# A change to a kernel

A Trainium2 kernel in raw Bass. Each change is traced through the code before it is run; then its result is given, and at the end why.

## The inputs

From the reference program:

~~~python
kernel_name = 'mk_prb_d2_jaxref_r8_d4d57d'
~~~

The reference program's inputs, by name, type and shape:

~~~text
L0_attn_X: float32 [8, 256, 128]
L0_attn_ln_g: float32 [128]
L0_attn_ln_b: float32 [128]
L0_attn_W_up1: float32 [256, 128]
L0_attn_conv_w: float32 [256, 1, 4]
L0_attn_conv_b: float32 [256]
L0_attn_W_ll: float32 [288, 256]
L0_attn_b_ll: float32 [288]
L0_attn_A_log: float32 [256, 16]
L0_attn_W_up2: float32 [256, 128]
L0_attn_W_down: float32 [128, 256]
L0_attn_b_down: float32 [128]
L0_ffn_Wr: float32 [128, 8]
L0_ffn_W1: float32 [8, 128, 512]
L0_ffn_b1: float32 [8, 512]
L0_ffn_W2: float32 [8, 512, 128]
L0_ffn_b2: float32 [8, 128]
L1_attn_Wq: float32 [8, 16, 16]
L1_attn_Wk: float32 [8, 16, 16]
L1_attn_Wv: float32 [8, 16, 16]
L1_attn_W1: float32 [128, 128]
L1_attn_W2: float32 [128, 128]
L1_attn_gn_w: float32 [128]
L1_attn_gn_b: float32 [128]
L1_ffn_Wr: float32 [128, 16]
L1_ffn_br: float32 [16]
L1_ffn_W1: float32 [16, 128, 512]
L1_ffn_b1: float32 [16, 512]
L1_ffn_W2: float32 [16, 512, 128]
L1_ffn_b2: float32 [16, 128]
~~~

## The kernel

This version passes the check below. Parts that the changes do not touch are left out, as marked.

~~~python
from contextlib import ExitStack
import concourse.bass as bass
from concourse import mybir
F32 = mybir.dt.float32
BF16 = mybir.dt.bfloat16
I32 = mybir.dt.int32
U32 = mybir.dt.uint32
ALU = mybir.AluOpType
ACT = mybir.ActivationFunctionType
AX = mybir.AxisListType
P = 128
NB, L = 8, 256
T = NB * L
NT = T // P
CH = 512
# ... lines 16 to 19 left out
HID = 512
HC = HID // P
E0, KTOP = 8, (T * 2) // 8
E1 = 16
# ... lines 24 to 27 left out
HEADS, HD = 8, 16
SC = 384
EPS = 1e-5
ROW1 = P + 2
ROW = P + E0
PB = HID + P
ROUNDS = 16
class Chain:
# ... lines 36 to 42 left out
    def more(self, ins):
# ... lines 44 to 52 left out
def layer_pair(nc, x, cf, mask_d, bits_i, bits_f, cols, conv_t, w_up1, w_up2, w_ll, a_log, a_log_t, w_down,
               wr0, w1_0, w2_0, b2_0, wq, wk, wv, wg, wo, wr1, br1, w1_1, w2_1, b_1, out):
    ctx = ExitStack()
    with ctx:
        def sb(name, shape, dt=F32):
            return ctx.enter_context(nc.sbuf_tensor(name, shape, dt))
        def sem(name):
            return ctx.enter_context(nc.semaphore(name))
        bank = [ctx.enter_context(nc.psum_tensor(f"bank{i}", [P, 512], F32)) for i in range(8)]
# ... lines 62 to 64 left out
        xnT = sb("xnT", [P, T])
        hbuf = sb("hbuf", [P, 2, HC, CH])
# ... lines 67 to 69 left out
        xm = sb("xm", [P, NH2, T])
        gate = sb("gate", [P, NH2, T])
# ... lines 72 to 101 left out
        NCOL = cols.shape[1]
        colv = sb("colv", [P, NCOL])
# ... lines 104 to 114 left out
        sc = sb("sc", [P, NT, E1])
# ... lines 116 to 136 left out
        zf = zbuf[:, :, :, :].rearrange("p a b l -> p (a b l)")
# ... lines 138 to 144 left out
        xmf = xm[:, :, :].rearrange("p h t -> p (h t)")
        xg = xmf[:, 0:4 * 4 * ROW].rearrange("p (a q r) -> p a q r", a=4, q=4)
        xgT = xmf[:, 4096 - 1024:4096].rearrange("p (a s) -> p a s", a=2)
        hot = gate[:, 0, :].bitcast(BF16).rearrange("p (a t r) -> p a t r", a=2, t=NT)
        ye = gate[:, 1, 0:1024].rearrange("p (a q d) -> p a q d", a=2, q=4)
        rows = nc.dram_tensor("token_rows", [T, ROW], F32, kind="Internal").ap()
        moe = nc.dram_tensor("expert_sums", [T, P], F32, kind="Internal").ap()
        latef = delta[:, :, :].rearrange("p h t -> p (h t)")
# ... lines 153 to 161 stand in the diff
        w2r = arena[:, :].rearrange("p (e c d) -> p e c d", e=E1, c=HC)
        w1f = w1b[:, :, :].rearrange("p a h -> p (a h)")
        w2f = w2b[:, :, :, :].rearrange("p a c d -> p (a c d)")
        xs = xnT[:, 0:8 * ROW1].rearrange("p (k r) -> p k r", k=8)
        ys = w1f[:, 4 * P:8 * P].rearrange("p (k d) -> p k d", k=4)
        xsT = sb("xsT", [P, 2, P])
        hs = hbuf[:, 0, :, :].rearrange("p (a b) t -> p a (b t)", a=2)[:, :, 0:HID]
# ... lines 169 to 175 stand in the diff
        b2p = zbuf[0:3, 0:2, :, :].rearrange("p a b l -> p (a b l)").bitcast(BF16).rearrange("p (e d) -> p e d", e=E1)
        inc8 = sb("inc8", [P, 1, E1], I32)
        ekf = sb("ekf", [P, SLOTT])
        mkb = sb("mkb", [P, NT, E1], BF16)
        slot = sb("slot", [P, 2, NT], I32)
        eidx = sb("eidx", [P, SLOTT], I32)
# ... lines 182 to 193 stand in the diff
                 "ld_x0 ld_x1 ld_x2 ld_x3 ld_i ld_r ld_s sum_ready norm_ready norm_root shift_ready norm2_ready ld_c ld_w ld_late pe_done dve_done wconv_ready act_link dve_link pool_link "
                 "ps_ready ps_free psd_ready psd_free ab_ready ab_free dw_ready cbc_ready p_ready q_ready p_free "
                 "y_free xcur_ready rest_ready w_less_1 sp_ps sp_free pro_x pro_xe pro_bt pro_bte bd_ready csp_hi csp_r csp_mid csp_r2 csp_lo "
                 "cb_ready m_ready m_evac yg_ready dn_ready dn_evac "
                 "u_ready h_ready d_ready w1_in0 w1_in1 w2_in0 w2_in1 layer0 rows_x gates_ready rows_g moe_zero hot_ready cp_ready id_ready "
                 "xg_in0 xg_in1 xg_in2 xg_in3 xg_ps xg_sb ye_ready added moe_in0 moe_in1 moe_in2 moe_in3 "
# ... lines 200 to 206 stand in the diff
            for s in range(E0 + 3):
                for lag, f in stages:
# ... lines 209 to 214 stand in the diff
                    k = t - lag
                    if not isinstance(k, int) or 0 <= k < SLOTT:
                        f(k, (u - lag) % 8)
            for t in range(8):
                step(t, t)
            with eng.Fori(0, SLOTT // 8 - 1) as i:
                for u in range(8):
                    step(i * 8 + (8 + u), u)
# ... lines 223 to 228 left out
        def _(dve):
# ... lines 230 to 242 left out
            def normalize(dst, source, nth, q):
# ... lines 244 to 249 left out
                dve.sem_inc(S["norm_ready"], 1)
            def normalize_by(q):
# ... lines 252 to 254 left out
                V.scalar_tensor_tensor(out=bn[:, t, 11], in0=bn[:, t, 6], scalar=-1.0, in1=bn[:, t, 10],
                                       op0=ALU.mult, op1=ALU.mult).then_inc(S["shift_ready"], 1)
# ... lines 257 to 269 left out
            dve.sem_inc(S["dve_done"], 2)
# ... lines 271 to 276 left out
            def softmax_scale(E, nth):
                s = sc[:, :, 0:E]
                dve.wait_ge(S["sm_exp"], nth)
                link(V.tensor_reduce(sm[:, 1, :], s, AX.X, ALU.add))
                link(V.reciprocal(sm[:, 2, :], sm[:, 1, :]))
                link(V.tensor_tensor(s, s, bc(sm[:, 2, :], E), ALU.mult))
# ... lines 283 to 291 left out
            with dve.Fori(0, ROUNDS // 4) as j:
                link.loop(j, 28)
                for r in range(4):
# ... lines 295 to 299 left out
                    dve.sem_inc(S["cnt_in"], 1)
# ... lines 301 to 310 left out
            dve.sem_inc(S["cnt_in"], 1)
# ... lines 312 to 314 left out
            dve.sem_inc(S["cnt_in"], 1)
# ... lines 316 to 323 left out
            def rounded(c):
                dve.wait_ge(S["exp_r"], c + 1)
                V.tensor_scalar(rests[c], exps[c], 1.0, -1.0, ALU.add, ALU.add).then_inc(S["w_less_1"], 1)
# ... lines 327 to 345 left out
            dve.sem_inc(S["cnt_in"], 1)
            link(V.tensor_tensor(gts[:, :, :], choice, s0, ALU.mult))
            dve.sem_inc(S["gates_ready"], 1)
# ... lines 349 to 388 left out
            def mult(b, s):
# ... lines 390 to 397 left out
            def finish(b, par):
# ... lines 399 to 405 left out
                dve.sem_inc(S["y_free"], 1)
                V.tensor_tensor(yg[:, par, :, :], yg[:, par, :, :], gate[:, :, bass.ds(b * L, L)], ALU.mult).then_inc(S["yg_ready"], 1)
# ... lines 408 to 431 left out
            dve.sem_inc(S["dve_done"], 1)
            for q in range(4):
                dve.wait_ge(S["pe_done"], q + 2)
                t = acc[:, 4 * q:4 * q + 4, :].rearrange("p t d -> p (t d)")
                V.tensor_tensor(t, t, bank[q % 2][:, :], ALU.add).then_inc(S["dve_done"], 1)
            def one_hot(e):
                if e > 1:
                    dve.wait_ge(S["cp_ready"], e - 1)
                V.tensor_tensor(hot[:, e % 2, :, :], iota_p[:, None, :].broadcast_to([P, NT, P]),
                                place[:, :, e:e + 1].broadcast_to([P, NT, P]), ALU.is_equal).then_inc(S["hot_ready"], 1)
# ... lines 442 to 446 left out
            def gated(e):
# ... lines 448 to 453 left out
                V.tensor_tensor(y, y, xg[:, e % 4, :, P + e:P + e + 1].broadcast_to([P, 4, P]), ALU.mult).then_inc(S["ye_ready"], 1)
            expert_steps(((0, one_hot), (0, indices), (3, gated)))
            dve.sem_inc(S["layer0"], 1)
            def layer0_sum(q):
                dve.wait_ge(S[f"moe_in{q}"], 16)
                link(V.tensor_tensor(acc[:, 4 * q:4 * q + 4, :], acc[:, 4 * q:4 * q + 4, :], xn[:, 4 * q:4 * q + 4, :], ALU.add))
# ... lines 460 to 462 left out
                    norm_stats(acc, 2, q)
                if q:
                    normalize(xn, acc, 2, q - 1)
# ... lines 466 to 472 stand in the diff
            pre = [zs[:, 1536 + 256 * w:1792 + 256 * w].rearrange("p (t e) -> p t e", t=NT) for w in range(2)]
            ek = selb[:, :, :].rearrange("p n m -> p (n m)").bitcast(F32)[:, 0:SLOTT * E1].rearrange("p (k e) -> p k e", e=E1)
            within = bank[5][:, 0:NT * E1].rearrange("p (t e) -> p t e", t=NT)
            total = bank[5][:, NT * E1:2 * NT * E1].rearrange("p (t e) -> p t e", t=NT)
            def best(half):
                for t in range(8 * half, 8 * half + 8):
                    link.more(V.max(mx8[:, t, :], sc[:, t, :]))
                dve.wait_ge(S["dve_link"], link.n)
            def best_index(half):
                for t in range(8 * half, 8 * half + 8):
                    link.more(V.max_index(ix8[:, t, :], mx8[:, t, :], sc[:, t, :]))
                dve.wait_ge(S["dve_link"], link.n)
            def chosen(w):
                link(V.tensor_copy(ixf[:, w, :], ix8[:, :, w]))
                link(V.tensor_tensor(oh[w], iota_e[:, None, :].broadcast_to([P, NT, E1]),
                                     ixf[:, w, :, None].broadcast_to([P, NT, E1]), ALU.is_equal))
            def either():
# ... lines 490 to 496 stand in the diff
                link(V.tensor_copy(pre[1 - cur][:, 0:d, :], pre[cur][:, 0:d, :]))
                link(V.tensor_tensor(pre[1 - cur][:, d:NT, :], pre[cur][:, d:NT, :], pre[cur][:, 0:NT - d, :], ALU.add))
            ti = inc8[:, 0, :]
            def tiles():
                link(V.tensor_tensor(esm[:, 0, :], pre[0][:, NT - 1, :], total[:, NT - 1, :], ALU.add))
                link(V.tensor_scalar(ti, esm[:, 0, :], float(P - 1), None, ALU.add))
                link(V.tensor_scalar(ti, ti, 7, None, ALU.logical_shift_right))
                link(V.tensor_copy(esm[:, 1, :], ti))
                link(V.memset(esm[:, 2, :], 1.0))
            def tile_sums():
                link(V.tensor_tensor_scan(esm[:, 3, :], esm[:, 2, :], esm[:, 1, :], 0.0, ALU.mult, ALU.add))
                link(V.tensor_tensor(esm[:, 4, :], esm[:, 3, :], esm[:, 1, :], ALU.subtract))
                link(V.tensor_scalar(esm[:, 4, :], esm[:, 4, :], float(P), None, ALU.mult))
            def slot_numbers():
                link(V.tensor_tensor(pre[0], pre[0], within, ALU.add))
                link(V.tensor_tensor(pre[0], pre[0], esm[:, 4, None, :].broadcast_to([P, NT, E1]), ALU.add))
            def slots(w):
                link(V.tensor_tensor(oh[w], oh[w], pre[0], ALU.mult))
                link(V.tensor_reduce(ixf[:, w, :], oh[w], AX.X, ALU.add))
                link(V.tensor_copy(slot[:, w, :], ixf[:, w, :]))
            def tile_experts():
                link(V.tensor_tensor(ek, iota_k[:, :, None].broadcast_to([P, SLOTT, E1]),
                                     esm[:, 3, None, :].broadcast_to([P, SLOTT, E1]), ALU.is_ge))
            def tile_experts2():
# ... lines 521 to 576 stand in the diff
                rt = hbuf[:, 1, 2 + q % 2, :]
                dve.wait_ge(S["gate_sb"], q + 1)
                link.more(V.tensor_scalar(oT[:, o], oT[:, o], colv[:, C_GB:C_GB + 1], None, ALU.add))
                dve.wait_ge(S["groot"], q + 1)
                link(V.reciprocal(rt, rt))
                link(V.tensor_tensor(rt, bank[q][:, :], rt, ALU.mult))
# ... lines 583 to 589 stand in the diff
                dve.wait_ge(S["hT_ps"], k + 1)
                if later(k, 2):
                    dve.wait_ge(S["y_ps"], k - 1)
                V.tensor_copy(hT[:, u % 2, :], bank[2 + u % 2][:, :]).then_inc(S["hT_sb"], 1)
            def y_out(k, u):
# ... lines 595 to 597 left out
                V.tensor_scalar(ys[:, u % 4, :], bank[6 + u % 2][:, 0:P], xs[:, u, P + 1:P + 2], None, ALU.mult).then_inc(S["y_sb"], 1)
            slot_steps(dve, ((2, h_out), (LAG, y_out)))
        @block.sync
        def _(sp):
            xv = x.rearrange("(t p) d -> p t d", p=P)
            for q in range(4):
                sp.dma_start(acc[:, 4 * q:4 * q + 4, :], xv[:, 4 * q:4 * q + 4, :]).then_inc(S[f"ld_x{q}"], 16)
            sp.dma_start(ident[:, :], cf[:, 0:P]).then_inc(S["ld_i"], 16)
            sp.dma_start(wr0s[:, :], wr0).then_inc(S["ld_r"], 16)
            for dst, src in ((bis[:, :, :, :], bits_i), (bfs[:, :, :, :], bits_f)):
                sp.dma_start(dst, src).then_inc(S["ld_s"], 16)
            for dst, src in ((colv[:, :], cols), (cfs[:, :], cf[:, P:P + 514]),
                             (abar[:, 0:4, :, :].rearrange("p a b l -> p (a b l)"), cf[:, P + 514:])):
                sp.dma_start(dst, src).then_inc(S["ld_c"], 16)
            for k in range(K):
                sp.dma_start(convb[:, k, :], conv_t[k, :].partition_broadcast(P)).then_inc(S["ld_w"], 16)
            for dst, src in ((wup1, w_up1), (wup2, w_up2),
# ... lines 615 to 618 left out
                sp.dma_start(dst, src).then_inc(S["ld_w"], 16)
            def weights1(e):
                if e > 1:
                    sp.wait_ge(S["u_ready"], (e - 1) * HC)
                sp.dma_start(w1b[:, e % 2, :], w1_0[e, :, :]).then_inc(S[f"w1_in{e % 2}"], 16)
            def weights2(e):
                if e > 1:
                    sp.wait_ge(S["ye_ready"], e - 1)
                for dst, src in ((w2b[:, e % 2, :, :].rearrange("p c d -> p (c d)"), w2_0[e, :, :]),
                                 (b2b[:, e % 2, :], b2_0[e, :].partition_broadcast(P))):
                    sp.dma_start(dst, src).then_inc(S[f"w2_in{e % 2}"], 16)
# ... lines 630 to 632 left out
            sp.wait_ge(S["norm_ready"], 4)
            sp.dma_start(rows.rearrange("(t p) r -> p t r", p=P)[:, :, 0:P], xn[:, :, :]).then_inc(S["rows_x"], 16)
            sp.wait_ge(S["gates_ready"], 1)
            sp.dma_start(rows.rearrange("(t p) r -> p t r", p=P)[:, :, P:ROW], gts[:, :, :]).then_inc(S["rows_g"], 16)
            sp.wait_ge(S["dve_done"], 7)
# ... lines 638 to 643 stand in the diff
                sp.dma_start(w2r[:, e, :, :].rearrange("p e c d -> p e (c d)"),
                             w2_1.rearrange("e p h -> p e h")[:, e, :]).then_inc(S["ld_w1"], 16)
# ... lines 646 to 652 left out
            sp.wait_ge(S["added"], 64 * E0)
# ... lines 654 to 656 left out
            sp.wait_ge(S["layer0"], 1)
            sp.dma_start(bias1, b_1).then_inc(S["ld_b"], 16)
            sp.wait_ge(S["b_split"], 1)
            sp.wait_ge(S["gv_ready"], 4)
            for part, src in enumerate((bhi, bmid, blo)):
                sp.dma_start(b1p[part:part + 1, :, :], src[:, 0:HID]).then_inc(S["ld_bp"], 16)
                sp.dma_start(b2p[part:part + 1, :, :], src[:, HID:PB]).then_inc(S["ld_bp"], 16)
            sp.wait_ge(S["scattered"], 33 * 16)
            sp.wait_ge(S["gate_ps"], 4)
            def load(k, u):
                if not isinstance(k, int):
                    sp.wait_ge(S["added1"], k * 16 - 112)
                sp.dma_start(xs[:, u, :], xd[bass.ds(k * P, P), :]).then_inc(S[f"xs_in{u}"], 16)
            for u in range(8):
                load(u, u)
            for q in range(4):
                sp.wait_ge(S["dve_done"], 17 + q)
# ... lines 674 to 678 left out
            sp.wait_ge(S["added1"], SLOTT * 16)
            sp.wait_ge(S["sum_out"], 64)
        @block.tensor
        def _(pe):
# ... lines 683 to 689 left out
            for q in range(5):
                if q < 4:
                    transpose_norm(xn, 0, 0, (q,))
                if q:
                    pe.wait_ge(S["ps_free"], q)
# ... lines 695 to 698 left out
            m.then_inc(S["pe_done"], 1)
# ... lines 700 to 707 left out
            pe.wait_ge(S["ps_free"], 8)
# ... lines 709 to 746 left out
            def pro1(b, par):
                pe.wait_ge(S["xcur_ready"], b + 1)
                if not (isinstance(b, int) and b == 0):
                    pe.wait_ge(S["m_evac"], b)
                    pe.wait_ge(S["pro_bte"], b)
                    pe.wait_ge(S["dn_evac"], b - 1) if not (isinstance(b, int) and b == 1) else None
# ... lines 753 to 760 left out
            def pro2(b, par):
                pe.wait_ge(S["pro_xe"], b + 1)
                pe.sem_inc(S["pe_past"], 1)
# ... lines 764 to 777 left out
            def y_sum(b, s):
# ... lines 779 to 782 left out
                pe.matmul(Y[:, h * L:(h + 1) * L], ident[:, :], zb[:, s % 8, 0, :], start=(s == 0), stop=(s == 15),
                          skip_group_check=True).then_inc(S["p_free"], 1)
# ... lines 785 to 789 left out
            def main(b, par, more):
                first = isinstance(b, int) and b == 0
                pe.wait_ge(S["csp_lo"], b + 1)
                for s in range(16):
# ... lines 794 to 800 left out
                    pe.matmul(o[:, :, P:L], xT[:, par, 1, h * P:(h + 1) * P], bd[:, par, 1, 2 * n2:2 * n2 + 2, 0:P],
                              start=False, stop=True, skip_group_check=True).then_inc(S["dw_ready"], 1)
# ... lines 803 to 840 left out
            for q in range(4):
                pe.wait_ge(S["dve_done"], 3 if q < 2 else 2 + q)
# ... lines 843 to 845 left out
                m.then_inc(S["pe_done"], 1)
# ... lines 847 to 862 left out
            def up0(e):
                pe.wait_ge(S[f"w1_in{e % 2}"], 16 * (e // 2 + 1))
                pe.wait_ge(S["xg_sb"], e + 1)
                for c in range(HC):
                    if e:
                        pe.wait_ge(S["h_ready"], (e - 1) * HC + c + 1)
                    else:
                        pe.wait_ge(S["dve_done"], 7)
                    pe.matmul(bank[c][:, :], w1b[:, e % 2, c * P:(c + 1) * P], xgT[:, e % 2, :], start=True, stop=True
                              ).then_inc(S["u_ready"], 1)
            def down0(e):
# ... lines 874 to 877 left out
                for q in range(4):
                    for c in range(HC):
                        m = pe.matmul(bank[4 + e % 2][:, q * P:(q + 1) * P], hbuf[:, e % 2, c, q * P:(q + 1) * P],
# ... lines 881 to 950 stand in the diff
                if q > 1:
                    pe.wait_ge(S["groot"], q - 1)
                pe.matmul(bank[4 + q % 2][:, :], average, hbuf[:, 1, q % 2, :], start=True, stop=True).then_inc(S["gv_ready"], 1)
            gate_in(0)
            gate_in(1)
            for q in range(4):
                pe.matmul(bank[q][:, :], centre, retT[:, q * CH:(q + 1) * CH], start=True, stop=True).then_inc(S["gc_ready"], 1)
# ... lines 958 to 961 left out
            for q in range(4):
                pe.wait_ge(S["dve_done"], 13 + q)
# ... lines 964 to 966 left out
                m.then_inc(S["pe_done"], 1)
            pe.wait_ge(S["dve_done"], 20)
# ... lines 969 to 980 left out
            def up(k, u):
# ... lines 982 to 985 left out
                pe.sem_inc(S["pe_past"], 1)
# ... lines 987 to 996 left out
            def down(k, u):
# ... lines 998 to 1001 left out
                pe.sem_inc(S["pe_past"], 1)
# ... lines 1003 to 1009 left out
        def _(act):
# ... lines 1011 to 1014 left out
            def turned_out(q, first):
                act.wait_ge(S["ps_ready"], first + q + 1)
                nc.scalar.activation(xnT[:, q * CH:(q + 1) * CH], bank[q][:, :], ACT.Copy).then_inc(S["ps_free"], 1)
            def turned2_out(q):
                act.wait_ge(S["ps_ready"], 4 + q + 1)
                nc.scalar.activation(z2p[:, 2 * q:2 * q + 2, K - 1:K - 1 + L], bank[Z2_BANK[q]][:, :].rearrange("p (b l) -> p b l", b=2),
                                     ACT.Identity, scale=colv[:, C_LNG:C_LNG + 1], bias=colv[:, C_LNB:C_LNB + 1]
                                     ).then_inc(S["ps_free"], 1)
# ... lines 1023 to 1039 left out
            act.wait_ge(S["ld_c"], 48)
# ... lines 1041 to 1043 left out
            nc.scalar.activation(sc[:, :, 0:E0], sc[:, :, 0:E0], ACT.Exp).then_inc(S["sm_exp"], 1)
# ... lines 1045 to 1051 left out
            with act.Fori(0, NC) as j:
                for q in range(4):
                    h = q % 2
                    act.wait_ge(S["psd_ready"], j * 4 + q + 1)
                    act.sem_inc(S["act_past"], 1)
                    if q < 2:
                        nc.scalar.activation(xm[:, h, bass.ts(j, CH)], bank[q][:, :], ACT.Silu,
                                             bias=colv[:, C_CB + h:C_CB + h + 1]).then_inc(S["psd_free"], 1)
                    else:
                        nc.scalar.activation(gate[:, h, bass.ts(j, CH)], bank[q][:, :], ACT.Silu).then_inc(S["psd_free"], 1)
            for c in range(9):
# ... lines 1063 to 1066 left out
                if c:
                    act.wait_ge(S["abs_r"], c)
                    nc.scalar.activation(exps[c - 1], exps[c - 1], ACT.Exp, scale=-1.0).then_inc(S["exp_r"], 1)
            def pro_a(b, par):
# ... lines 1071 to 1075 left out
                nc.scalar.activation(xT[:, par, :, :].rearrange("p c d -> p (c d)"), bank[6][:, :], ACT.Copy).then_inc(S["ee"], 1)
# ... lines 1077 to 1081 left out
                nc.scalar.activation(csp[0:N, par, :], ccur[:, par, :], ACT.Copy).then_inc(S["pro_xe"], 1)
                act.wait_ge(S["pro_xe"], b + 1)
                act.sem_inc(S["csp_hi"], 1)
            def pro_b(b, par):
# ... lines 1086 to 1091 left out
                nc.scalar.activation(csp[32:32 + N, par, :], cres[:, 0, :], ACT.Copy).then_inc(S["csp_mid"], 1)
                act.wait_ge(S["csp_r2"], b + 1)
                nc.scalar.activation(csp[64:64 + N, par, :], cres[:, 1, :], ACT.Copy).then_inc(S["csp_lo"], 1)
# ... lines 1095 to 1101 left out
            def down_a(b, par):
                act.wait_ge(S["dn_ready"], b + 3)
                act.sem_inc(S["act_past"], 1)
                nc.scalar.activation(ymt[:, bass.ds(b * L, L)], bank[6][:, 0:L], ACT.Identity,
                                     bias=colv[:, C_DN:C_DN + 1]).then_inc(S["dn_evac"], 1)
            def main(b, par, more):
                for s in range(16):
                    n2, h = s // 2, s % 2
                    act.wait_ge(S["ab_free"], b * 16 + s + 1)
                    act.sem_inc(S["act_past"], 1)
                    for r in range(2):
                        n = 2 * n2 + r
                        m = nc.scalar.activation(abar[:, s % 8, r, :], delta[:, h, bass.ds(b * L, L)], ACT.Exp,
                                                 scale=negs[:, h, n:n + 1])
# ... lines 1116 to 1142 left out
            def gelus(e):
                if e > 1:
                    act.wait_ge(S["d_ready"], e - 1)
                for c in range(HC):
                    act.wait_ge(S["u_ready"], e * HC + c + 1)
                    k = C_B10 + e * HC + c
                    nc.scalar.activation(hbuf[:, e % 2, c, :], bank[c][:, :], ACT.Gelu, bias=colv[:, k:k + 1]
                                         ).then_inc(S["h_ready"], 1)
            def rows_out(e):
# ... lines 1152 to 1154 left out
                nc.scalar.activation(xgT[:, e % 2, :], bank[6][:, :], ACT.Copy).then_inc(S["xg_sb"], 1)
            expert_steps(((2, gelus), (1, rows_out)))
            for q in range(4):
# ... lines 1158 to 1200 stand in the diff
            def square(q):
                act.wait_ge(S["gc_ready"], q + 1)
                if q > 1:
                    act.wait_ge(S["gv_ready"], q - 1)
                nc.scalar.activation(hbuf[:, 1, q % 2, :], bank[q][:, :], ACT.Square).then_inc(S["gsq_ready"], 1)
            def root(q):
                act.wait_ge(S["gv_ready"], q + 1)
                if q > 1:
                    act.wait_ge(S["dve_done"], 11 + q)
                nc.scalar.activation(hbuf[:, 1, 2 + q % 2, :], bank[4 + q % 2][:, :], ACT.Sqrt, bias=colv[:, C_EPS:C_EPS + 1]
                                     ).then_inc(S["groot"], 1)
# ... lines 1212 to 1217 left out
            def x_out(k, u):
# ... lines 1219 to 1221 left out
                nc.scalar.activation(xsT[:, u % 2, :], bank[4 + u % 2][:, 0:P], ACT.Copy).then_inc(S["xT_sb"], 1)
# ... lines 1223 to 1226 left out
                nc.scalar.activation(hs[:, u % 2, :], bank[u % 2][:, :], ACT.Relu).then_inc(S["h_sb"], 1)
            slot_steps(act, ((0, x_out), (1, relu)))
        @block.gpsimd
# ... lines 1230 to 1237 stand in the diff
            blank = bd[:, 0, 0, :, :].rearrange("p n t -> p (n t)")
            link(nc.gpsimd.memset(blank[:, 0:ROW1], 0.0))
            link(nc.gpsimd.memset(blank[:, P:P + 1].bitcast(I32), T))
            nc.gpsimd.dma_start(xd.rearrange("(p k) d -> p k d", p=P), blank[:, None, 0:ROW1].broadcast_to([P, SLOTT, ROW1])
                                ).then_inc(S["scattered"], 16)
            nc.gpsimd.dma_start(moe.rearrange("(p k) d -> p k d", p=P), blank[:, None, 0:P].broadcast_to([P, NT, P])
                                ).then_inc(S["moe_zero"], 16)
            pool.wait_ge(S["ld_w"], 10 * 16)
# ... lines 1246 to 1251 stand in the diff
            pool.wait_ge(S["scattered"], 16)
            pool.wait_ge(S["moe_zero"], 16)
            def pro_x(b, par):
                if not (isinstance(b, int) and b < 2):
                    pool.wait_ge(S["pro_x"], b - 1)
                pool.sem_inc(S["pool_past"], 1)
                nc.gpsimd.tensor_copy(xcur[:, par, :, :], xm[:, :, bass.ds(b * L, L)]).then_inc(S["xcur_ready"], 1)
            def pro_c(b, par):
# ... lines 1260 to 1265 left out
                nc.gpsimd.tensor_tensor(cb[:, par, :], ccur[:, par, :], bcur[:, par, :], ALU.mult).then_inc(S["cb_ready"], 1)
            def pro_m(b, par):
                pool.wait_ge(S["csp_mid"], b + 1)
                pool.sem_inc(S["pool_past"], 1)
# ... lines 1270 to 1324 left out
            def add(e):
# ... lines 1326 to 1328 left out
                for q in range(4):
                    nc.gpsimd.indirect_dma_start(
                        out=moe, out_offset=bass.IndirectOffsetOnAxis(ap=idx[:, 4 * e + q:4 * e + q + 1], axis=0),
# ... lines 1332 to 1340 stand in the diff
            link(nc.gpsimd.tensor_copy(bhi, bias1))
            link(nc.gpsimd.tensor_tensor(bres, bias1, bhi, ALU.subtract))
            link(nc.gpsimd.tensor_copy(bmid, bres))
            link(nc.gpsimd.tensor_tensor(bres, bres, bmid, ALU.subtract))
            link(nc.gpsimd.tensor_copy(blo, bres))
            pool.sem_inc(S["b_split"], 1)
# ... lines 1347 to 1354 left out
            def add1(k, u):
# ... lines 1356 to 1358 left out
                pool.sem_inc(S["pool_past"], 1)
# ... lines 1360 to 1365 left out
def kernel(**inputs):
# ... lines 1367 to 1385 left out
    average = (head @ head.T / HD).astype(f)
# ... lines 1387 to 1422 left out
    ins = {k: nc.dram_tensor(f"in_{k}", v.shape, mybir.dt.from_np(v.dtype), kind="ExternalInput").ap()
# ... lines 1424 to 1428 left out
~~~

## The check

Each version is built for the chip and then run in the instruction-level simulator with its race detector on. The run must end, and the outputs must be finite and agree with the reference within bounds. A version can fail by a data race, a semaphore race, a deadlock, NaN or inf, wrong values, a read of memory that it has not written, or a refusal by the build. The simulator fills memory that was never written with NaN and refuses most reads of bytes that still belong to an earlier tile. The race detector takes semaphore waits and drains, with what follows from them, as order. Queue order serves between TensorE's matmuls and transposes, except in the row-tile case below; on another engine it does not order a compute instruction's write after an earlier compute instruction's read, whatever the distance. It also counts as data races, when nothing orders them, two engines on one PSUM bank and 32-partition quadrant, reads included; two matmuls from different row tiles of one tiling mode into one bank and quadrant; and two Pool instructions in which different Q7 cores both read or both write the same 16 partitions, the cores being counted from each operand's start partition. A wait on an engine's compute instruction covers its earlier compute instructions. Most reads of SBUF or PSUM bytes last written under another tensor's name are refused, padding included.

## Change 1, to the kernel above

~~~diff
--- before.py
+++ after.py
@@ -153,9 +153,11 @@
         maskd = latef[:, 0:HEADS * SC].rearrange("p (h c) -> p h c", h=HEADS)
         centre = latef[:, HEADS * SC:HEADS * SC + P]
         average = latef[:, HEADS * SC + P:HEADS * SC + 2 * P]
+        qdec = latef[:, HEADS * SC + 2 * P:HEADS * SC + 3 * P]
         zs = z2p[:, :, :].rearrange("p b l -> p (b l)")
         wqs, wks, wvs, wgs, wos = (zs[:, k * P:(k + 1) * P] for k in (0, 1, 2, 4, 5))
         wr1s = zs[:, 3 * P:3 * P + E1]
+        wkvr = zs[:, P:3 * P + E1]
         wvr = zs[:, 2 * P:3 * P + E1]
         br1s = zs[:, 6 * P:6 * P + E1]
         w1r = bd[:, :, :, :, :].rearrange("p a c n t -> p (a c n t)")[:, 0:E1 * HID].rearrange("p (e h) -> p e h", e=E1)
@@ -169,7 +171,7 @@
         hT = hbuf[:, 1, :, :].rearrange("p (a b) t -> p a (b t)", a=2)[:, :, 0:HID]
         bias1 = w2f[0:E1, 0:PB]
         bhi = w2f[0:E1, PB:PB + PB // 2].bitcast(BF16)
-        bres = latef[0:E1, HEADS * SC + 2 * P:HEADS * SC + 2 * P + PB]
+        bres = latef[0:E1, HEADS * SC + 3 * P:HEADS * SC + 3 * P + PB]
         bmid = bcur[:, :, :].rearrange("n a l -> n (a l)")[:, 0:PB // 2].bitcast(BF16)
         blo = ccur[:, :, :].rearrange("n a l -> n (a l)")[:, 0:PB // 2].bitcast(BF16)
         b1p = delta[0:3, :, :].rearrange("p h t -> p (h t)").bitcast(BF16).rearrange("p (e h) -> p e h", e=E1)
@@ -182,12 +184,15 @@
         esm = sb("esm", [P, 5, E1])
         xd = nc.dram_tensor("slots_in", [SLOTS, ROW1], F32, kind="Internal").ap()
         kT = w1f[:, 0:2 * L].rearrange("p (a l) -> p a l", a=2)
-        qm = xm[:, :, :].rearrange("p a (h l) -> p a h l", h=HEADS)
-        vmf = [zf, gate[:, 0, :]]
-        vm = [v.rearrange("p (t h d) -> p t h d", t=2, h=HEADS) for v in vmf]
-        pbuf = hbuf[:, 1, :, 0:SC]
-        vtok = gate[:, 1, :].rearrange("p (t d) -> p t d", t=NT)
-        oT = gate[:, 1, :]
+        qm = xm[:, 0, 0:4 * L].rearrange("p (a r l) -> p a r l", a=2, r=2)
+        qd = xm[:, 0, 4 * L:5 * L].rearrange("p (a l) -> p a l", a=2)
+        ktok = xm[:, 1, 0:NB * P].rearrange("p (b d) -> p b d", b=NB)
+        smat = xm[:, 1, NB * P:2 * NB * P].rearrange("p (b d) -> p b d", b=NB)
+        vmf = gate[:, :, :].rearrange("p h t -> p (h t)")
+        vm4 = vmf.rearrange("p (t j q d) -> p t j q d", t=NT, j=4, q=4)
+        pm = [f.rearrange("p (j r c n) -> p j r c n", j=4, r=2, c=2) for f in (hbuf[:, 1, :, :].rearrange("p c t -> p (c t)"), zf)]
+        parity = sb("parity", [P, 4])
+        oT = xm[:, 1, :]
         retT = hbuf[:, 0, :, :].rearrange("p c t -> p (c t)")
         C_LNG, C_LNB, C_CB, C_BD, C_BB, C_BC, C_DN, C_B10, C_GW, C_GB, C_EPS, C_HEAD = 0, 1, 2, 4, 6, 7, 8, 9, 41, 42, 43, 44
         names = ("act_past pe_past pool_past "
@@ -200,7 +205,7 @@
                  "ee abs_r exp_r sm_exp ln_r cnt_in cnt_out "
                  "ld_w1 ld_b ld_bp b_split scattered xs_in0 xs_in1 xs_in2 xs_in3 xs_in4 xs_in5 xs_in6 xs_in7 xT_ps xT_sb h_ps h_sb hT_ps hT_sb y_ps y_sb "
                  "sum_out added1 "
-                 "qk_ps qk_sb s_ready pm_ready pm_free r_free vm_zero gc_ready gsq_ready gv_ready groot gate_ps gate_sb").split()
+                 "kv_ps kv_sb parity_ready kd_ready st_ps st_sb qk_ps qk_sb qd_sb s_ready pm_ready r_ps r_free vm_zero gc_ready gsq_ready gv_ready groot gate_ps gate_sb").split()
         S = {n: sem(n) for n in names}
         block = ctx.enter_context(nc.Block())
         def expert_steps(stages):
@@ -209,6 +214,7 @@
                     if 0 <= s - lag < E0:
                         f(s - lag)
         Z2_BANK = (4, 5, 6, 1)
+        KV_BANK = (4, 5, 6, 7, 0, 1, 2, 3)
         def slot_steps(eng, stages):
             def step(t, u):
                 for lag, f in stages:
@@ -466,7 +472,7 @@
             link(V.tensor_scalar(xnw[:, :, P].bitcast(I32), iota_e, float(P), own_p, ALU.mult, ALU.add))
             dve.sem_inc(S["dve_done"], 1)
             dve.wait_ge(S["act_link"], 6)
-            dve.wait_ge(S["ld_late"], 8 * 16)
+            dve.wait_ge(S["ld_late"], 16 * 16)
             link(V.tensor_tensor(sc[:, :, :], sc[:, :, :], br1s[:, None, :].broadcast_to([P, NT, E1]), ALU.add))
             softmax_less_max(E1, "act_link", 6, sc[:, :, :], "smax1")
             oh = [zs[:, 1024 + 256 * w:1280 + 256 * w].rearrange("p (t e) -> p t e", t=NT) for w in range(2)]
@@ -490,7 +496,7 @@
                 link(V.tensor_tensor(mkb[:, :, :], oh[0], oh[1], ALU.add))
                 dve.sem_inc(S["dve_done"], 1)
             def before():
-                dve.wait_ge(S["pe_done"], 12)
+                dve.wait_ge(S["pe_done"], 6)
                 link(V.memset(pre[0][:, 0:1, :], 0.0))
                 link(V.tensor_copy(pre[0][:, 1:NT, :], total[:, 0:NT - 1, :]))
             def double(cur, d):
@@ -521,56 +527,41 @@
                 link(V.tensor_reduce(ekf[:, :], ek, AX.X, ALU.add))
                 link(V.tensor_scalar(eidx[:, :], ekf[:, :], float(E1 - 1), None, ALU.min))
                 dve.sem_inc(S["dve_done"], 1)
-            def route(b, h):
-                if b == 0:
-                    if h == 1:
-                        softmax_scale(E1, 2)
-                    if h in (3, 4):
-                        best(h - 3)
-                    if h in (5, 6):
-                        best_index(h - 5)
-                    if h == 7:
-                        chosen(0)
-                if b == 1:
-                    if h == 0:
-                        chosen(1)
-                    if h == 1:
-                        either()
-                    if h == 5:
-                        before()
-                    if h == 6:
-                        double(0, 1)
-                    if h == 7:
-                        double(1, 2)
-                if b == 2:
-                    if h == 0:
-                        double(0, 4)
-                    if h == 1:
-                        double(1, 8)
-                    if h == 2:
-                        tiles()
-                    if h == 3:
-                        tile_sums()
-                    if h == 4:
-                        slot_numbers()
-                    if h in (5, 6):
-                        slots(h - 5)
-                    if h == 7:
-                        dve.sem_inc(S["dve_done"], 1)
-                        tile_experts()
-                if b == 3 and h == 0:
-                    tile_experts2()
-            def decay(b, h):
-                dve.wait_ge(S["s_ready"], b * 8 + (h + 1))
-                dve.wait_ge(S["pm_free"], b * 8 + (h + 5))
-                V.tensor_tensor(pbuf[:, h % 4, :], bank[h % 4][:, 0:SC], maskd[:, h, :], ALU.mult).then_inc(S["pm_ready"], 1)
-            for b in range(4):
-                for h in range(HEADS):
-                    decay(b, h)
-                    route(b, h)
-            with dve.Fori(0, NB - 4) as i:
-                for h in range(HEADS):
-                    decay(i + 4, h)
+            def slots_known():
+                dve.sem_inc(S["dve_done"], 1)
+                tile_experts()
+            route = (lambda: softmax_scale(E1, 2), lambda: best(0), lambda: best(1), lambda: best_index(0), lambda: best_index(1),
+                     lambda: chosen(0), lambda: chosen(1), either, before, lambda: double(0, 1), lambda: double(1, 2),
+                     lambda: double(0, 4), lambda: double(1, 8), tiles, tile_sums, slot_numbers, lambda: slots(0),
+                     lambda: slots(1), slots_known, tile_experts2)
+            turns = ((0, 2), (2, 4), (4, 6), (6, 8), (8, 11), (11, 14), (14, 17), (17, 20))
+            def states(half):
+                dve.wait_ge(S["st_ps"], half + 1)
+                V.scalar_tensor_tensor(out=smat[:, 4 * half:4 * half + 4, :], in0=bank[6 + half][:, :].rearrange("p (b d) -> p b d", b=4),
+                                       scalar=float(HD), in1=average[:, None, :].broadcast_to([P, 4, P]), op0=ALU.mult, op1=ALU.mult
+                                       ).then_inc(S["st_sb"], 1)
+            def query_decay(b):
+                dve.wait_ge(S["qk_sb"], b + 1)
+                if b > 1:
+                    dve.wait_ge(S["r_ps"], b - 1)
+                V.tensor_tensor(qd[:, b % 2, :], bank[4][:, P:L], qdec, ALU.mult).then_inc(S["qd_sb"], 1)
+            def decay(b, j):
+                dve.wait_ge(S["s_ready"], b * 4 + j + 1)
+                if b > 1:
+                    dve.wait_ge(S["r_ps"], b - 1)
+                V.tensor_tensor(pm[b % 2][:, j, :, :, :], bank[j][:, :].rearrange("p (r c n) -> p r c n", r=2, c=2),
+                                maskd[:, 2 * j:2 * j + 2, None, 0:P].broadcast_to([P, 2, 2, P]), ALU.mult).then_inc(S["pm_ready"], 1)
+            query_decay(0)
+            for b in range(NB):
+                for j in range(4):
+                    decay(b, j)
+                    if b == 0 and j < 2:
+                        states(j)
+                    if b < 2:
+                        for step in route[slice(*turns[4 * b + j])]:
+                            step()
+                if b + 1 < NB:
+                    query_decay(b + 1)
             dve.sem_inc(S["dve_done"], 1)
             for q in range(4):
                 o = slice(q * CH, (q + 1) * CH)
@@ -583,7 +574,7 @@
                 V.scalar_tensor_tensor(out=oT[:, o], in0=rt, scalar=colv[:, C_GW:C_GW + 1], in1=oT[:, o],
                                        op0=ALU.mult, op1=ALU.add).then_inc(S["dve_done"], 1)
             for q in range(4):
-                dve.wait_ge(S["pe_done"], 13 + q)
+                dve.wait_ge(S["pe_done"], 7 + q)
                 t = acc[:, 4 * q:4 * q + 4, :].rearrange("p t d -> p (t d)")
                 V.tensor_tensor(t, t, bank[q][:, :], ALU.add).then_inc(S["dve_done"], 1)
             def h_out(k, u):
@@ -638,6 +629,9 @@
             for dst, src in ((latef[:, 0:HEADS * SC + 2 * P], mask_d), (wqs, wq), (wks, wk), (wvs, wv), (wgs, wg), (wos, wo),
                              (wr1s, wr1), (br1s, br1[0, :].partition_broadcast(P))):
                 sp.dma_start(dst, src).then_inc(S["ld_late"], 16)
+            for h in range(HEADS):
+                sp.dma_start(qdec[h * HD:(h + 1) * HD, :], mask_d[P - 1, h * SC + P:h * SC + L].partition_broadcast(HD)
+                             ).then_inc(S["ld_late"], 16)
             def resident(q):
                 e = slice(4 * q, 4 * q + 4)
                 sp.dma_start(w1r[:, e, :], w1_1.rearrange("e p h -> p e h")[:, e, :]).then_inc(S["ld_w1"], 16)
@@ -881,70 +875,86 @@
                                       w2b[:, e % 2, c, :], start=(c == 0), stop=(c == HC - 1))
                 m.then_inc(S["d_ready"], 1)
             expert_steps(((2, up0), (0, compact), (1, turn_rows), (3, down0)))
-            pe.wait_ge(S["ld_late"], 8 * 16)
+            pe.wait_ge(S["ld_late"], 16 * 16)
             for q in range(5):
                 if q < 4:
                     transpose_norm(xn, 4, 0, (q,))
                 if q:
-                    for t in range(4 * q - 4, 4 * q):
-                        pe.wait_ge(S["ps_free"], 9 + min(t // 3, 3))
-                        m = pe.matmul(bank[t // 3][:, t % 3 * (P + E1):(t % 3 + 1) * (P + E1)], xnT[:, t * P:(t + 1) * P], wvr,
-                                      start=True, stop=True)
-                        if t % 3 == 2 or t == NT - 1:
-                            m.then_inc(S["pe_done"], 1)
+                    for b in range(2 * q - 2, 2 * q):
+                        pe.wait_ge(S["ps_free"], 8 + q)
+                        pe.matmul(bank[KV_BANK[b]][:, 0:2 * P + E1], xnT[:, 2 * b * P:(2 * b + 1) * P], wkvr, start=True, stop=True)
+                        pe.matmul(bank[KV_BANK[b]][:, 2 * P + E1:3 * P + 2 * E1], xnT[:, (2 * b + 1) * P:(2 * b + 2) * P], wvr,
+                                  start=True, stop=True).then_inc(S["kv_ps"], 1)
             pe.wait_ge(S["act_link"], 6)
             def choices():
                 pe.wait_ge(S["dve_done"], 9)
+                pe.wait_ge(S["kv_sb"], NB)
                 pe.matmul(bank[5][:, 0:NT * E1], ltri[:, :], mkb[:, :, :], start=True, stop=True)
                 pe.matmul(bank[5][:, NT * E1:2 * NT * E1], onesb[:, :], mkb[:, :, :], start=True, stop=True
                           ).then_inc(S["pe_done"], 1)
-            def project(b, par):
-                if not (isinstance(b, int) and b == 0):
-                    pe.wait_ge(S["qk_sb"], b)
-                pe.sem_inc(S["pe_past"], 1)
+            def project(b):
+                if b:
+                    pe.wait_ge(S["qd_sb"], b)
+                else:
+                    pe.wait_ge(S["kv_sb"], 1)
                 for w, o in ((wqs, 0), (wks, L)):
-                    m = pe.matmul(bank[4][:, o:o + L], w, xnT[:, bass.ds(b * L, L)], start=True, stop=True)
+                    m = pe.matmul(bank[4][:, o:o + L], w, xnT[:, b * L:(b + 1) * L], start=True, stop=True)
                 m.then_inc(S["qk_ps"], 1)
-            def scores(b, par, h):
-                if h == 0:
-                    pe.wait_ge(S["qk_sb"], b + 1)
-                pe.wait_ge(S["pm_ready"], b * 8 + (h + 1))
-                pe.matmul(bank[h % 4][:, 0:L], kT[:, par, 0:P], qm[:, par, h, :], start=True, stop=True)
-                pe.matmul(bank[h % 4][:, L:SC], kT[:, par, P:L], qm[:, par, h, P:L], start=True, stop=True
-                          ).then_inc(S["s_ready"], 1)
-            def retain(b, par, h):
-                if h == 0:
-                    pe.wait_ge(S["r_free"], b + 1)
-                pe.wait_ge(S["pm_ready"], b * 8 + (h + 5))
-                o = bank[6 + par]
-                pe.matmul(o[:, 0:L], vm[par][:, 0, h, :], pbuf[:, h % 4, 0:L], start=(h == 0), stop=False, skip_group_check=True)
-                pe.matmul(o[:, P:L], vm[par][:, 1, h, :], pbuf[:, h % 4, L:SC], start=False, stop=(h == HEADS - 1),
-                          skip_group_check=True).then_inc(S["pm_free"], 1)
-            def attend(b, par, more):
-                for h in range(HEADS):
-                    scores(b, par, h)
-                    if h >= 3:
-                        retain(b, par, h - 3)
-                    elif not (isinstance(b, int) and b == 0):
-                        retain(b - 1, 1 - par, h + 5)
-                    if h == 4 and more:
-                        project(b + 1, 1 - par)
-                    if h == 4 and isinstance(b, int) and b == 1:
-                        choices()
-            project(0, 0)
-            for b in range(3):
-                attend(b, b % 2, True)
-            with pe.Fori(0, 2) as i:
-                attend(i * 2 + 3, 1, True)
-                attend(i * 2 + 4, 0, True)
-            attend(7, 1, False)
-            for h in range(5, HEADS):
-                retain(7, 1, h)
+            def scores(b):
+                pe.wait_ge(S["qk_sb"], b + 1)
+                if b:
+                    pe.wait_ge(S["pm_ready"], b * 4)
+                else:
+                    pe.wait_ge(S["kv_sb"], NB)
+                for r in range(2):
+                    for c in range(2):
+                        for j in range(4):
+                            rows = slice(32 * j, 32 * j + 32)
+                            m = pe.matmul(bank[j][:, (2 * r + c) * P:(2 * r + c + 1) * P], kT[rows, b % 2, c * P:(c + 1) * P],
+                                          qm[rows, b % 2, r, c * P:(c + 1) * P], start=True, stop=True)
+                            if r and c:
+                                m.then_inc(S["s_ready"], 1)
+            def states():
+                pe.wait_ge(S["kd_ready"], 1)
+                pe.wait_ge(S["kv_sb"], NB)
+                for b in range(NB):
+                    m = pe.matmul(bank[6 + b // 4][:, b % 4 * P:(b % 4 + 1) * P], ktok[:, b, :],
+                                  vm4[:, 2 * b, :, 0:4:3, :], start=True, stop=True)
+                    if b % 4 == 3:
+                        m.then_inc(S["st_ps"], 1)
+            def retain(b):
+                pe.wait_ge(S["pm_ready"], b * 4 + 4)
+                pe.wait_ge(S["qd_sb"], b + 1)
+                pe.wait_ge(S["st_sb"], 2)
+                if b > 1:
+                    pe.wait_ge(S["r_free"], b - 1)
+                o = bank[6 + b % 2]
+                for c in range(2):
+                    for r in range(2):
+                        for j in range(4):
+                            pe.matmul(o[32 * j:32 * j + 32, c * P:(c + 1) * P],
+                                      vm4[:, 2 * b + c, j, 2 * r:2 * r + 2, :].rearrange("p q d -> p (q d)"),
+                                      pm[b % 2][:, j, r, c, :], start=(c == 0 and r == 0), stop=False, skip_group_check=True)
+                for j in range(4):
+                    m = pe.matmul(o[32 * j:32 * j + 32, P:L], smat[:, b, 32 * j:32 * j + 32], qd[:, b % 2, :],
+                                  start=False, stop=True, skip_group_check=True)
+                m.then_inc(S["r_ps"], 1)
+            project(0)
+            states()
+            for b in range(NB):
+                scores(b)
+                if b:
+                    retain(b - 1)
+                if b + 1 < NB:
+                    project(b + 1)
+                if b == 1:
+                    choices()
+            retain(NB - 1)
             def gate_in(q):
                 if q > 1:
                     pe.wait_ge(S["gate_sb"], q - 1)
                 else:
-                    pe.wait_ge(S["r_free"], NB + 2)
+                    pe.wait_ge(S["r_free"], NB)
                 pe.matmul(bank[6 + q % 2][:, :], wgs, xnT[:, q * CH:(q + 1) * CH], start=True, stop=True).then_inc(S["gate_ps"], 1)
             def variance(q):
                 pe.wait_ge(S["gsq_ready"], q + 1)
@@ -1158,43 +1168,37 @@
                 norm_root(2, q)
             for q in range(4):
                 turned_out(q, 8)
-            for k in range(6):
-                act.wait_ge(S["pe_done"], 6 + k)
-                t = slice(3 * k, min(3 * k + 3, NT))
-                o = bank[k][:, 0:(t.stop - t.start) * (P + E1)].rearrange("p (t c) -> p t c", c=P + E1)
-                nc.scalar.activation(vtok[:, t, :], o[:, :, 0:P], ACT.Copy)
-                m = nc.scalar.activation(sc[:, t, :], o[:, :, P:P + E1], ACT.Copy)
+            def tokens(b):
+                return bank[KV_BANK[b]][:, P:3 * P + 2 * E1].rearrange("p (t c) -> p t c", c=P + E1)
+            for b in range(NB):
+                act.wait_ge(S["kv_ps"], b + 1)
+                m = nc.scalar.activation(sc[:, 2 * b:2 * b + 2, :], tokens(b)[:, :, P:P + E1], ACT.Copy)
             m.then_inc(S["act_link"], 1)
-            def qk_out(b, par):
+            act.wait_ge(S["vm_zero"], 1)
+            for b in range(NB):
+                for t in range(2):
+                    nc.scalar.activation(vm4[:, 2 * b + t, :, 0:4:3, :], tokens(b)[:, t, 0:P].rearrange("p (j r d) -> p j r d", j=4, r=2),
+                                         ACT.Copy)
+                nc.scalar.activation(ktok[:, b, :], bank[KV_BANK[b]][:, 0:P], ACT.Copy).then_inc(S["kv_sb"], 1)
+            def qk_out(b):
                 act.wait_ge(S["qk_ps"], b + 1)
-                if not (isinstance(b, int) and b < 2):
-                    act.wait_ge(S["pm_free"], b * 8)
-                act.sem_inc(S["act_past"], 1)
-                nc.scalar.activation(kT[:, par, :], bank[4][:, L:2 * L], ACT.Copy)
-                for h in range(HEADS):
-                    nc.scalar.activation(qm[:, par, h, :], bank[4][:, 0:L], ACT.Copy, scale=colv[:, C_HEAD + h:C_HEAD + h + 1])
-                v4 = vtok[:, bass.ds(b * 2, 2), :].rearrange("p t (h d) -> p t h d", h=HEADS)
-                out4 = vmf[par].rearrange("p (t r) -> p t r", t=2)
-                step = P + HD
-                nc.scalar.activation(out4[:, :, 0:7 * step].rearrange("p t (h r) -> p t h r", r=step)[:, :, :, 0:HD],
-                                     v4[:, :, 0:7, :], ACT.Copy)
-                nc.scalar.activation(out4[:, :, 7 * step:7 * step + HD], v4[:, :, 7, :], ACT.Copy).then_inc(S["qk_sb"], 1)
-            def ret_out(b, par):
-                act.wait_ge(S["pm_free"], b * 8 + 16)
-                act.sem_inc(S["act_past"], 1)
-                nc.scalar.activation(retT[:, bass.ds(b * L, L)], bank[6 + par][:, 0:L], ACT.Copy).then_inc(S["r_free"], 1)
-            act.wait_ge(S["vm_zero"], 1)
-            qk_out(0, 0)
+                if b > 1:
+                    act.wait_ge(S["s_ready"], b * 4 - 4)
+                nc.scalar.activation(kT[:, b % 2, :], bank[4][:, L:2 * L], ACT.Copy)
+                for r in range(2):
+                    m = nc.scalar.activation(qm[:, b % 2, r, :], bank[4][:, 0:L], ACT.Copy, scale=parity[:, r:r + 1])
+                m.then_inc(S["qk_sb"], 1)
+            def ret_out(b):
+                act.wait_ge(S["r_ps"], b + 1)
+                nc.scalar.activation(retT[:, b * L:(b + 1) * L], bank[6 + b % 2][:, 0:L], ACT.Copy).then_inc(S["r_free"], 1)
+            act.wait_ge(S["parity_ready"], 1)
             act.wait_ge(S["dve_link"], dve_at["smax1"])
             nc.scalar.activation(sc[:, :, :], sc[:, :, :], ACT.Exp).then_inc(S["sm_exp"], 1)
-            qk_out(1, 1)
-            with act.Fori(0, 3) as i:
-                ret_out(i * 2, 0)
-                qk_out(i * 2 + 2, 0)
-                ret_out(i * 2 + 1, 1)
-                qk_out(i * 2 + 3, 1)
-            ret_out(6, 0)
-            ret_out(7, 1)
+            qk_out(0)
+            for b in range(1, NB):
+                qk_out(b)
+                ret_out(b - 1)
+            ret_out(NB - 1)
             for q in range(4):
                 act.wait_ge(S["gate_ps"], q + 1)
                 nc.scalar.activation(oT[:, q * CH:(q + 1) * CH], bank[6 + q % 2][:, :], ACT.Silu).then_inc(S["gate_sb"], 1)
@@ -1230,8 +1234,7 @@
         def _(pool):
             link = Chain(pool, S["pool_link"])
             for name, n in (("psd_free", 4), ("ab_free", 8), ("p_ready", 2), ("y_free", 1), ("p_free", 8), ("dn_evac", 1), ("dn_ready", 2),
-                            ("pm_free", 8), ("pm_ready", 4),
-                            ("r_free", 2)):
+                            ):
                 pool.sem_inc(S[name], n)
             link(nc.gpsimd.memset(z2p[:, :, 0:K - 1], 0.0))
             link(nc.gpsimd.memset(csp[:, :, :], 0.0))
@@ -1246,6 +1249,9 @@
             for k in range(K):
                 m = nc.gpsimd.tensor_tensor(wconv[:, k, :], wup1, convb[:, k, :], ALU.mult)
             m.then_inc(S["wconv_ready"], 1)
+            pool.wait_ge(S["ld_c"], 48)
+            link(nc.gpsimd.tensor_tensor(parity[:, :], colv[:, C_HEAD:C_HEAD + 4], colv[:, C_HEAD + 4:C_HEAD + 8], ALU.add))
+            nc.gpsimd.tensor_tensor(parity[:, 0:2], parity[:, 0:2], parity[:, 2:4], ALU.add).then_inc(S["parity_ready"], 1)
             pool.wait_ge(S["norm_ready"], 4)
             nc.gpsimd.tensor_tensor(acc[:, :, :], acc[:, :, :], xn[:, :, :], ALU.add).then_inc(S["sum_ready"], 1)
             pool.wait_ge(S["psd_free"], 4 + 4 * NC)
@@ -1332,9 +1338,14 @@
                         in_=ye[:, e % 2, q, :], in_offset=None, compute_op=ALU.add).then_inc(S["added"], 16)
             expert_steps(((0, gather), (3, add)))
             pool.wait_ge(S["added"], 64 * E0)
-            for v in vmf:
-                m = nc.gpsimd.memset(v, 0.0)
-            m.then_inc(S["vm_zero"], 1)
+            nc.gpsimd.memset(vmf, 0.0).then_inc(S["vm_zero"], 1)
+            pool.wait_ge(S["ld_late"], 16 * 16)
+            for b in range(NB):
+                pool.wait_ge(S["kv_sb"], b + 1)
+                m = nc.gpsimd.tensor_tensor(ktok[:, b, :].rearrange("p (h d) -> p h d", h=HEADS),
+                                            ktok[:, b, :].rearrange("p (h d) -> p h d", h=HEADS),
+                                            maskd[:, :, P - 1:P].broadcast_to([P, HEADS, HD]), ALU.mult)
+            m.then_inc(S["kd_ready"], 1)
             pool.wait_ge(S["ld_b"], 16)
             pool.wait_ge(S["dve_done"], 10)
             link.n = link.n + NB
~~~

### Trace

**1. Hunks in order.**
- Views: `qdec` at `latef` 3328:3456, `wkvr` at `zs` 128:400.
- `bres` moves to 3456.
- `qm`, `qd`, `ktok`, `smat`, `oT` now lie in `xm`. `vm4` fills `gate`, `pm` is `hbuf[:,1]` and `zf`, and `parity` is a new tensor.
- Semaphores: `pm_free` goes; `kv_ps kv_sb parity_ready kd_ready st_ps st_sb qd_sb r_ps` come. `KV_BANK` is added.
- DVE: `ld_late` 256, `pe_done` 6 and 7+q, new `route`/`turns`, `states`, `query_decay`, `decay`.
- SP: eight `qdec` DMAs.
- PE: k/v/router projection in eight banks; new `project`, `scores`, `states`, `retain`; `gate_in` wait.
- ACT: new evacuations, `qk_out`, `ret_out`.
- Pool: three initial increments removed; `parity`, `vmf` memset and `ktok` scaling added.

**2. View sizes.** `delta` holds 2·2048 = 4096 columns. `qdec` ends at 3072+384 = 3456, and `bres` takes 640 more, ending at exactly 4096. `qm` is 1024 columns and `qd` takes 1024:1536 of `xm[:,0]`. `ktok` and `smat` are 1024 each and fill `xm[:,1]`. `vm4` is 16·4·4·16 = 4096, and each `pm` is 4·2·2·128 = 2048. All fit.

**3. Who used those bytes before?** `xg` is `xmf` 0:2176 and `xgT` 3072:4096. ACT writes `ktok` after `vm_zero`, which Pool issues after `added` 64·E0; the adds depend on `ye_ready`, hence on the last `xg` reads. `smat` is written after `st_ps`, a PE instruction later than every `xgT` read. The `gate` memset comes after the same `added`, so `hot` and `ye` are finished. No bytes come under another tensor's name.

**4. `ld_late`.** There are eight loads plus eight row loads, 16·16 = 256, and every printed wait is for 256. The broadcasts cover partitions 16h..16h+15 for h = 0..7, all 128. `b1p` later overwrites part of `delta` behind `gv_ready` 4, which follows `retain(7)` and so every `qdec` read.

**5. Projection banks.** q=1 puts b=0,1 in banks 4,5; q=2 puts b=2,3 in 6,7; q=3 puts b=4,5 in 0,1 with `ps_free` ≥ 11; q=4 puts b=6,7 in 2,3 with 12. Could a transpose in banks 0..3 be overwritten before its copy? `ps_free` 11 means `turned_out(0..2)` are done and 12 means all are; this closes it. Columns are k 0:128, v 128:256, router 256:272, then v and router 272:416. `tokens` reads 128:416 as two groups of 144, which matches. The second `start=True` clears bits but no data, as the Trainium skill's PSUM page states, so the first output survives.

**6. ACT evacuation.** Router copies precede `act_link` 6, so DVE can begin softmax. Then `vm_zero` is awaited, v goes to q = 0 and 3, k goes to `ktok`, and `kv_sb` reaches 8. Pool waits `kv_sb` b+1 and scales in place. PE `states` waits `kd_ready` and `kv_sb` 8. No cycle appears: the projection does not need Pool.

**7. Parity.** The first add gives h+(h+4); the second adds columns 2,3 to 0,1, giving even and odd head masks. The first is linked before the second, and ACT waits `parity_ready`. The added link is the fifth on `pool_link`; `Chain` and the looped users are left out, so whether any hidden absolute count depends on it is not decidable here.

**8. Scores.** For j, rows 32j..32j+31 of `kT` meet `qm` of parity r, leaving head 2j+r. The Trainium skill's TensorE page allows operand starts at 0/32/64/96. Does a bank receive two row tiles? Row tile j writes only `bank[j]`, in four column blocks; different row tiles use different banks. Across trips, `pm_ready` 4b means DVE has consumed all four banks. For b=0, `kv_sb` 8 frees banks 0..3.

**9. `s_ready` order.** Increments come on r=c=1 for j=0,1,2,3, so DVE waits 4b+j+1 for bank j. Could a later tile's increment satisfy an earlier wait? The TensorE page says that matmuls complete in program order even across row tiles, so count 4b+1 belongs to j=0. The detector does not count queue order between two matmuls from different row tiles of one tiling mode into one bank and quadrant; whether its semaphore accounting differs is left as a doubt. This remains the weakest point. `qk_out(2)` overwrites `kT[0]` at `s_ready` 4, which needs all four increments, so it is safe either way.

**10. First trips.** `project(0)` waits `kv_sb` 1. `qk_out(0)` follows the Exp, whose DVE input precedes `query_decay(0)`. DVE then waits `qk_sb` 1 and reads bank 4 after ACT's last read, so the two do not collide. `project(1)` waits `qd_sb` 1, which covers ACT through `qk_sb`. DVE in b=0 does decay 0, `states(0)`, decay 1, `states(1)`, giving `st_sb` 2. Route entries 0..7 end with `either`, so `dve_done` is 9.

**11. b=1.** PE: `scores(1)` needs `pm_ready` 4; `retain(0)` needs `qd_sb` 1 and `st_sb` 2; `project(2)` needs `qd_sb` 2, given at the end of DVE's b=0; then `choices`. DVE's `before` waits `pe_done` 6, which is five earlier plus `choices`. DVE's `decay(1,0)` precedes it with `s_ready` 5 already due. Does `choices` need later DVE work? It needs only `dve_done` 9, already given, and `kv_sb` 8, for which PE `states` has already waited, so no deadlock. `slots_known` makes 10, `tile_experts2` 11, the end 12; the output waits 13+q and 7+q agree.

**12. Middle and last trips.** At b=3, `decay` reuses `pm[1]` after `r_ps` 2, that is, after `retain(1)`. PE issues `retain(1)` after `scores(2)`, before `project(3)`. ACT: `qk_out(3)` gets `qk_ps` 4, then `ret_out(2)`. `retain(3)` waits `r_free` 2, so bank 7 has been copied. Last, `retain(7)` waits `pm_ready` 32, `qd_sb` 8, `r_free` 6. `gate_in` waits `r_free` 8, freeing banks 6 and 7 and `smat` before `oT` is written. The removed initial credits match these rebased waits.

**13. Accumulation in `retain`.** Each j writes quadrant j with full 128-row operands, so one row tile is used. `start` at c=r=0 clears that quadrant of the bank; c=1 first overwrites columns 128:256, then r=1 and the state term add. The lhsT for r=0 is [v, 0] and for r=1 [0, v], placing heads at 32j+16r. Correct.

**14. Algebra.** `ktok` carries mask row m, column 127, decay 127−m. `qdec` carries partition 127, query 128+i, decay 1+i. The product is 128+i−m, the dropped cross block. `smat` multiplies by 16·`average`, which is a 0/1 head-block mask if `head` is 0/1. A scale or row normalisation inside `mask_d` would break this, but the host code that fills it is left out. Reusing columns 0:128 for both diagonal blocks fits a Toeplitz mask.

**15. Operand legality.** `decay`, `states` and `query_decay` each have one PSUM input and an SBUF output. Pool touches SBUF only. The output of a projection is 416 columns, inside a bank. `parity` adds 16 bytes, small growth.

**16. Weighing.** No certain fault was met. The riskiest new access is DVE's read of `bank[j]` after row-tiled scores, closed by `dve.wait_ge(S["s_ready"], b * 4 + j + 1)` with in-order completion. Residual doubts are the detector's treatment of those increments, the hidden mask contents and the hidden link counts. A pass is forecast.

Verdict before the run: it passes the check (chance of passing: 73 in 100).

### Result

The version passed the check. It also gave the right result on a Trainium2 chip.

## Why change 1 passed

A near version deadlocked:

~~~text
DeadlockException: Deadlock detected!
simulate(): machine quiescent with 60 timeline(s) still parked — deadlock:
  core 0 I-1559: parked on SemWait { wait: SyncWait { sync_type: semaphore, id: 121, ant_name: Some("act_link"), wait_mode: sem_ge_imm, wait_value: Some(6), wait_reg: None }, receive_overhead_ns: 11 }
  core 0 I-2084: parked on SemWait { wait: SyncWait { sync_type: semaphore, id: 194, ant_name: Some("b_split"), wait_mode: sem_ge_imm, wait_value: Some(1), wait_reg: None }, receive_overhead_ns: 0 }
[cut]
~~~

From that version to this one (the hunks that bear on the fault; 4 others are left out):

~~~diff
--- before.py
+++ after.py
@@ -215,4 +215,5 @@
                         f(s - lag)
         Z2_BANK = (4, 5, 6, 1)
+        KV_BANK = (4, 5, 6, 7, 0, 1, 2, 3)
         def slot_steps(eng, stages):
             def step(t, u):
@@ -881,7 +882,7 @@
                 if q:
                     for b in range(2 * q - 2, 2 * q):
-                        pe.wait_ge(S["ps_free"], 8 + max(q, min(b + 1, 4)))
-                        pe.matmul(bank[b][:, 0:2 * P + E1], xnT[:, 2 * b * P:(2 * b + 1) * P], wkvr, start=True, stop=True)
-                        pe.matmul(bank[b][:, 2 * P + E1:3 * P + 2 * E1], xnT[:, (2 * b + 1) * P:(2 * b + 2) * P], wvr,
+                        pe.wait_ge(S["ps_free"], 8 + q)
+                        pe.matmul(bank[KV_BANK[b]][:, 0:2 * P + E1], xnT[:, 2 * b * P:(2 * b + 1) * P], wkvr, start=True, stop=True)
+                        pe.matmul(bank[KV_BANK[b]][:, 2 * P + E1:3 * P + 2 * E1], xnT[:, (2 * b + 1) * P:(2 * b + 2) * P], wvr,
                                   start=True, stop=True).then_inc(S["kv_ps"], 1)
             pe.wait_ge(S["act_link"], 6)
~~~

The easiest place to break is the PE loop that interleaves `transpose_norm(xn, 4, 0, (q,))` with the projections. PE runs it in order, so a projection in trip q may wait only for copies of transposes already issued, 0 to q.

In the passing version `pe.wait_ge(S["ps_free"], 8 + q)` asks for `turned_out(0)` to `turned_out(q-1)`. `KV_BANK` puts b=0..3 in banks 4 to 7, which these transposes do not use, and b=4,5 in banks 0,1 at count 11, b=6,7 in banks 2,3 at 12. Every wait can be met.

The near version wrote `bank[b]` and waited `8 + max(q, min(b + 1, 4))`. At q=2, b=3 that is 12, which needs `turned_out(3)`, hence the transpose PE issues only in trip 3: PE waits on itself. ACT then never gets past `turned_out(3)`, so `act_link` 6 never comes. Pool gets no `kv_sb`, so `b_split`, later in its stream, stays unset. The printed part of the message, two of 60 parked timelines, names these two waits; the PE wait itself is likely in the cut part. The deciding rule is in-order issue in the printed code.

The trace in hindsight. The forecast was right. Step 5 decided it on banks: its placements and the counts 11 and 12 hold. It tested only overwriting, not whether each count can be reached before PE issues the next transpose; step 6's "No cycle appears: the projection does not need Pool" misses that PE could wait on its own later work.

One clause of step 2 is false: "`qd` takes 1024:1536 of `xm[:,0]`". `4 * L:5 * L` is 1024:1280, 256 columns; its conclusion that all fit stands.

The result settles step 9's doubt about `s_ready`, step 7's about hidden link counts and step 14's about the mask, for this run. Steps 2, 3, 7 and 14 rested partly on left-out lines (the shape of `delta`, the waits in `add`, the uses of `link`, the mask contents).

To carry over. When a change moves interleaved matmuls to other PSUM banks, check that each semaphore count awaited inside the loop can be reached from instructions the same engine has already issued, as well as that the bank is free.
